# A change to a kernel

A Trainium2 kernel in Tile for eight cores. Each change is traced through the code before it is run; then its result is given, and at the end why.

## The inputs

From the reference program:

~~~python
kernel_name = 'mk_xattn_seq_d2_seqx_r2_433d2f'
~~~

The reference program's inputs, by name, type and shape, before any split over the cores:

~~~text
x: bfloat16 [4, 1024, 512]
ctx_1024: bfloat16 [4, 1024, 512]
L0_xattn_Wq1: bfloat16 [16, 512, 32]
L0_xattn_Wk1: bfloat16 [16, 512, 32]
L0_xattn_Wv1: bfloat16 [16, 512, 32]
L0_xattn_Wq2: bfloat16 [16, 512, 32]
L0_xattn_Wk2: bfloat16 [16, 512, 32]
L0_xattn_Wv2: bfloat16 [16, 512, 32]
L0_xattn_ln1_g: bfloat16 [512]
L0_xattn_ln1_b: bfloat16 [512]
L0_xattn_ln2_g: bfloat16 [512]
L0_xattn_ln2_b: bfloat16 [512]
L0_xattn_ln3_g: bfloat16 [512]
L0_xattn_ln3_b: bfloat16 [512]
L0_xattn_fc1_w: bfloat16 [512, 512]
L0_xattn_fc1_b: bfloat16 [512]
L0_xattn_fc2_w: bfloat16 [512, 512]
L0_xattn_fc2_b: bfloat16 [512]
~~~

## The kernel

This version passes the check below. Parts that the changes do not touch are left out, as marked.

~~~python
import numpy as np
import ml_dtypes
import concourse.bass as bass
import concourse.tile as tile
from concourse import mybir
from concourse.masks import make_identity
from concourse.libnrt import PhysicalAddress, get_dma_mask_from_physical, logical_to_physical_core_id
from concourse.kernels.custom_comms.operand import DstId, remote_transfer
BF = mybir.dt.bfloat16
F32 = mybir.dt.float32
ALU = mybir.AluOpType
ACTF = mybir.ActivationFunctionType
AX = mybir.AxisListType
H, D, DK, S, B = 16, 512, 32, 1024, 4
EPS = 1e-5
NPT = 12
PVLAG = 7
GROUPS = [list(range(8))]
SCALE = 1.0 / np.sqrt(32.0)
SAFE_LO, SAFE_HI = 1e-25, 1e30
def input_shard_spec():
    four = (("core_a", "core_b"), None, None)
    return {"x": four, "ctx_1024": four}
# ... lines 24 to 45 left out
def kernel(tc, ins, outs):
    nc = tc.nc
    x, ctx = ins["x"], ins["ctx_1024"]
    W = {k: ins["L0_xattn_" + k] for k in (
# ... lines 50 to 63 left out
    PE, ACT, DVE, POOL = (mybir.EngineType.PE, mybir.EngineType.Activation,
                          mybir.EngineType.DVE, mybir.EngineType.Pool)
    with ExitStack() as es:
        cp = es.enter_context(tc.tile_pool(name="const", bufs=1))
        big = es.enter_context(tc.tile_pool(name="big", bufs=1))
        stg = es.enter_context(tc.tile_pool(name="stg", bufs=3))
        ptp = es.enter_context(tc.tile_pool(name="pt", bufs=NPT))
        wk = es.enter_context(tc.tile_pool(name="wk", bufs=2))
        sm = es.enter_context(tc.tile_pool(name="sm", bufs=3))
        psp = es.enter_context(tc.tile_pool(name="ps", bufs=1, space=bass.MemoryType.PSUM))
        es.enter_context(tc.manual_schedule(engines={PE, ACT, DVE, POOL, mybir.EngineType.SP}))
        def bank(b, shape, dtype=F32):
            two = int(np.prod(shape[1:])) * (2 if dtype == BF else 4) > 2048
            return psp.tile(shape, dtype, name="bk%d%s" % (b, "w" if two else ""), offset=2048 * b)
# ... lines 78 to 93 left out
        x_sb = big.tile([128, 8, D], BF, name="x_sb", tag="A")
        xv = x[0].rearrange("(j p two) d -> two p j d", p=64, two=2)
        def load_x(j):
            nc.sync.dma_start(out=x_sb[0:64, j:j + 4, :], in_=xv[bass.ds(par, 1)].squeeze(0)[:, j:j + 4])
            (nc.sync if j else nc.scalar).dma_start(out=x_sb[64:128, j:j + 4, :], in_=xv[bass.ds(npar, 1)].squeeze(0)[:, j:j + 4])
        load_x(0)
        tbl = cp.tile([128, 1], F32, name="tbl")
        nc.vector.memset(tbl[:], 0.0)
        nc.scalar.activation(tbl[:], tbl[:], ACTF.Exp)
        def load_half(name, eng, pool, dst=None, which=None):
            t = pool.tile([128, 8, 4, DK], BF, name="wst" if pool is stg else "w_" + name) if dst is None else dst
            wv = W[name].rearrange("(c h) (p j) k -> c p h (j k)", c=2, p=128)
            eng.dma_start(out=t[:].rearrange("p h j k -> p h (j k)") if dst is None else t,
                          in_=wv[bass.ds(par if which is None else which, 1)].squeeze(0))
            return t
        def relayout(dst, src, eng=None):
            (eng or nc.vector).tensor_copy(dst.rearrange("p j (h k) -> p h j k", k=DK), src)
        wk1n, wq1n = [stg.tile([128, 8, 4, DK], BF, name="wst") for _ in range(2)]
# ... lines 112 to 119 left out
        x0T = cp.tile([128, 4], BF, name="x0T")
        nc.sync.dma_start(out=x0T[:], in_=x[0, 0].rearrange("(p j) -> p j", p=128))
        diag = cp.tile([128, 2, 128], BF, name="diag")
        nc.sync.dma_start(out=diag[:], in_=diag_d[bass.ds(par, 1)].squeeze(0).rearrange("p q a i -> p q (a i)"))
        tidx = cp.tile([128, 8], F32, name="tidx")
        nc.sync.dma_start(out=tidx[:], in_=tidx_d[bass.ds(par, 1)].squeeze(0))
        ctx_sb = big.tile([128, 2, 4, D], BF, name="ctx_sb")
# ... lines 127 to 129 left out
        xo = big.tile([128, 4, D], BF, name="xo")
# ... lines 131 to 134 left out
        wq2n = stg.tile([128, 16, 4, DK], BF, name="wst")
# ... lines 136 to 138 left out
        for nme in ("fc1_w", "fc2_w"):
            t = stg.tile([128, 4, D], BF, name="wst")
            nc.sync.dma_start(out=t[:], in_=W[nme].rearrange("(c p) i -> p c i", p=128))
            fcn.append(t)
        tidx2 = cp.tile([128, 8], F32, name="tidx2")
        nc.sync.dma_start(out=tidx2[:], in_=tidx2_d[:, :])
        cols = cp.tile([128, 5, 4], BF, name="cols")
        for i, (nme, pat) in enumerate((("fc1_b", "(c p) -> p c"), ("ln2_g", "(c p) -> p c"), ("ln2_b", "(c p) -> p c"),
                                        ("ln3_g", "(p c) -> p c"), ("ln3_b", "(p c) -> p c"))):
            nc.sync.dma_start(out=cols[:, i, :], in_=W[nme].rearrange(pat, p=128))
        bc = {}
        for nme in ("ln1_g", "ln1_b", "ln2_g", "ln2_b", "fc2_b", "ln3_g", "ln3_b"):
            t = cp.tile([128, D], BF, name="bc_" + nme)
            nc.sync.dma_start(out=t[:], in_=W[nme][:].partition_broadcast(128))
            bc[nme] = t
        ident = cp.tile([128, 128], BF, name="ident")
        make_identity(nc, ident[:])
        ones = cp.tile([128, 128], BF, name="ones")
        nc.vector.memset(ones[:], 1.0)
        mhalf = cp.tile([128, 1], F32, name="mhalf")
        nc.vector.memset(mhalf[:], -0.5)
        ndiag = cp.tile([128, 2, 128], BF, name="ndiag")
        zeros = cp.tile([128, 248], BF, name="zeros")
        nc.gpsimd.memset(zeros[:], 0.0)
        colf = cp.tile([128, 5, 4], F32, name="colf")
        def vcopy(o, i):
            nc.vector.tensor_copy(o, i)
        def acopy(o, i):
            nc.scalar.copy(o, i)
        K1T = big.tile([128, 2, S], BF, name="K1T")
        Q1T = big.tile([128, 2, 2, 512], BF, name="Q1T")
        V1 = big.tile([128, 8, 8, 33], BF, name="V1")
        xT = big.tile([128, 4, S], BF, name="xT", tag="E")
        wk1 = big.tile([128, 4, 256], BF, name="wk1")
        wq1 = big.tile([128, 4, 256], BF, name="wq1")
        wk2 = big.tile([128, 4, 256], BF, name="wk2")
        wq2 = big.tile([128, 4, 512], BF, name="wq2")
        ctxT = big.tile([128, 4, S], BF, name="ctxT")
        V2 = [big.tile([128, 8, 8, 33], BF, name="V2_%d" % i) for i in range(2)]
        lens = cp.tile([128, 2, H], F32, name="lens")
        dnx = [0]
        def dn(shape, dtype=F32):
            dnx[0] = 1 if ring[1] == 3 else dnx[0] ^ 1
            return bank(6 + dnx[0], shape, dtype)
        ring = [0, 2]
        def next_sc(shape):
            t = bank(2 * (ring[0] % ring[1]), shape)
            ring[0] += 1
            return t
        def qcols(k, qs):
            return xT[:, k, :].rearrange("p (j two i) -> p j two i", two=2, i=64)[:, :, qs, :]
        def projT(dst, w, chunk, rhs_of_k, cpy, b=None):
            ps = dn([128, 512]) if b is None else bank(b, [128, 512])
            for k in range(4):
                nc.tensor.matmul(ps[:], w[:, k, 128 * chunk:128 * chunk + 128], rhs_of_k(k),
                                 start=(k == 0), stop=(k == 3))
            cpy(dst, ps[:])
        def k1_half(chunk, half, cpy=vcopy, b=None):
            projT(K1T[:, chunk, half * 512:(half + 1) * 512], wk1, chunk,
                  lambda k: xT[:, k, half * 512:(half + 1) * 512], cpy, b)
        def q1_part(chunk, qs, part, cpy=vcopy, b=None):
            ps = dn([128, 256]) if b is None else bank(b, [128, 256])
            for k in range(4):
                v = xT[:, k, :].rearrange("p (j two i) -> p j two i", two=2, i=64)
                nc.tensor.matmul(ps[:], wq1[:, k, 128 * chunk:128 * chunk + 128], v[:, 4 * part:4 * part + 4, qs, :],
                                 start=(k == 0), stop=(k == 3))
            cpy(Q1T[:, qs, chunk, 256 * part:256 * part + 256], ps[:])
        def q1_set(chunk, qs, cpy=vcopy, b=None):
            projT(Q1T[:, qs, chunk, :], wq1, chunk, lambda k: qcols(k, qs), cpy, b)
        def vproj2(dst, w, src, t, cpy=vcopy, b=None):
            ps = dn([128, 2, 256]) if b is None else bank(b, [128, 2, 256])
            for i in range(2):
                for k in range(4):
                    nc.tensor.matmul(ps[:, i, :], src[:, k, (t + i) * 128:(t + i + 1) * 128], w[:, :, k, :],
                                     start=(k == 0), stop=(k == 3))
            cpy(dst[:, t:t + 2, :, 0:32], ps[:].rearrange("p t (h k) -> p t h k", k=32))
        def block_q0(q0, name, n):
            bd = cp.tile([128, n, 4], BF, name="bd_" + name)
            nc.vector.memset(bd[:], 0.0)
            for j in range(4):
                vcopy(bd[32 * j:32 * j + 32, :, j], q0[32 * j:32 * j + 32, :])
            return bd
        def row0_energy(ps, kt, bd, n):
            for t in range(8):
                for ch in range(n):
                    nc.tensor.matmul(ps[:, t, 4 * ch:4 * ch + 4], kt(ch)[:, t * 128:(t + 1) * 128],
                                     bd[:, ch, :], start=True, stop=True)
        def row0_count(ps, n, m1):
            nz = sm.tile([128, 8, H], F32, name="nz")[:, :, 0:n]
            nc.vector.tensor_scalar(nz, ps[:], 0.0, None, op0=ALU.not_equal)
            if m1 is not None:
                nc.vector.tensor_tensor(nz, nz, m1.unsqueeze(2).broadcast_to([128, 8, n]), op=ALU.mult)
            cnt = sm.tile([128, H], F32, name="cnt")[:, 0:n]
            nc.vector.tensor_reduce(cnt, nz.rearrange("p t h -> p h t"), axis=AX.X, op=ALU.add)
            cntb = sm.tile([128, H], BF, name="cntb")[:, 0:n]
            vcopy(cntb, cnt)
            return cntb
        def allsum(cntb, n, b=None):
            pl = dn([128, n]) if b is None else bank(b, [128, n])
            nc.tensor.matmul(pl[:], ones[:], cntb, start=True, stop=True)
            return pl
        def len_mask(pl, n, tix, ln):
            vcopy(ln, pl[:])
            vm = sm.tile([128, 8, H], F32, name="vm")[:, :, 0:n]
            nc.vector.tensor_tensor(vm, tix[:].unsqueeze(2).broadcast_to([128, 8, n]),
                                    ln.unsqueeze(1).broadcast_to([128, 8, n]), op=ALU.is_lt)
            return vm
        def mask_v(V, vm, h0, n, eng):
            eng.tensor_tensor(V[:, :, h0:h0 + n, :], V[:, :, h0:h0 + n, :],
                              vm.unsqueeze(3).broadcast_to([128, 8, n, 33]), op=ALU.mult)
        nc.gpsimd.memset(V1[:, :, :, 32], 1.0)
        nc.gpsimd.memset(V2[0][:, :, :, 32], 1.0)
        def x_tile(j, cpy):
            ps = bank((6, 7, 4, 5)[j % 4], [128, 4, 128], BF)
            for k in range(4):
                nc.tensor.transpose(ps[:, k, :], x_sb[:, j, k::4], ident[:])
            cpy(xT[:, :, j * 128:(j + 1) * 128], ps[:])
        warm = bank(0, [128, 248])
        for _ in range(18):
            nc.tensor.matmul(warm[:], zeros[:, 0:128], zeros[:], start=True, stop=True)
        for j in range(4):
            x_tile(j, acopy if j % 2 else vcopy)
# ... lines 261 to 265 left out
        def start2():
            vproj2(V1, wv1, xT, 2, vcopy, 5)
            x_tile(4, vcopy)
            x_tile(5, vcopy)
            x_tile(6, acopy)
            x_tile(7, vcopy)
            relayout(wk1[:, :, 128:256], wk1n[:, 4:8])
            relayout(wq1[:, :, 128:256], wq1n[:, 4:8])
            k1_half(1, 0, acopy, 6)
            q1_part(1, 1, 0, vcopy, 4)
        q0ps = bank(5, [128, 2])
        q0 = cp.tile([128, 2], BF, name="q0")
        m0 = cp.tile([128, 4], F32, name="m0")
        def phase1_gen():
            vproj2(V1, wv1, xT, 4, vcopy)
            for ch in range(2):
                for k in range(4):
                    nc.tensor.matmul(q0ps[:, ch:ch + 1], wq1[:, k, 128 * ch:128 * ch + 128], x0T[:, k:k + 1],
                                     start=(k == 0), stop=(k == 3))
            vcopy(q0[:], q0ps[:])
# ... lines 286 to 305 left out
            for k in range(4):
                ps = dn([128, S], BF)
                for j in range(8):
                    nc.tensor.transpose(ps[:, j * 128:(j + 1) * 128], ctx_sb[:, j // 4, j % 4, k::4], ident[:])
                (acopy if k == 1 else vcopy)(ctxT[:, k, :], ps[:])
                if k == 1:
# ... lines 312 to 324 left out
            for t in range(0, 8, 2):
                vproj2(V2[0], wv2, ctxT, t, vcopy)
                yield
                if t == 0:
                    q1_part(0, 0, 1)
                    q1_part(1, 0, 1, acopy)
                    yield
            pair_exchange([(K2T[1], K2T[0]), (V2[1][:], V2[0][:])])
            yield
        fT = [big.tile([128, 4, D], BF, name="fT%d" % n) for n in range(2)]
        def fc_gen():
            for n in range(2):
                for i in range(4):
                    ps = bank(7, [128, 512], BF)
                    for o in range(4):
                        nc.tensor.transpose(ps[:, o * 128:(o + 1) * 128], fcn[n][:, o, i * 128:(i + 1) * 128], ident[:])
                    vcopy(fT[n][:, i, :], ps[:])
                    yield
        def step(g, n=1):
            for _ in range(n):
                if next(g, "end") == "end":
                    return False
            return True
        K2all = big.tile([128, 2, 2, S], BF, name="K2all", tag="A")
        K2T = [K2all[:, i] for i in range(2)]
        z1 = big.tile([128, 4, D], F32, name="z1", tag="C")
        zo = big.tile([128, 4, 256], F32, name="zo")
        zx = big.tile([128, 4, 256], BF, name="zx")
        zr = [big.tile([128, 2, 256], BF, name="zr%d" % i) for i in range(2)]
        Dall = big.tile([128, 2, 4, H], F32, name="Dall")
        pend = []
        pvt = {}
        def burst1(qs, m, ch, js, on_pe):
            d = 64 if js[0] == 2 * m + 1 else 0
            n = 128 * len(js)
            tiles = [next_sc([128, 2, 512]) for p in range(2)]
            masked = d and on_pe
            if masked:
                for r in range(4):
                    nc.tensor.matmul(tiles[r // 2][:, r % 2, 64:192], ident[:], ndiag[:, qs, :], start=True, stop=False,
                                     skip_group_check=True)
            for i, j in enumerate(js):
                o = d if i == 0 else 0
                for r in range(4):
                    nc.tensor.matmul(tiles[r // 2][:, r % 2, 128 * i + o:128 * i + 128],
                                     K1T[32 * r:32 * r + 32, ch, j * 128:(j + 1) * 128],
                                     Q1T[32 * r:32 * r + 32, qs, ch, m * 128 + o:m * 128 + 128],
                                     start=not masked, stop=True, skip_group_check=True)
            pts = []
            for p in range(2):
                pt = ptp.tile([128, 2, 512], BF, name="pt")
                if d:
                    nc.gpsimd.memset(pt[:, :, 0:64], 0.0)
                nc.scalar.activation(pt[:, :, d:n], tiles[p][:, :, d:n], ACTF.Exp, scale=SCALE)
                if d and not on_pe:
                    nc.gpsimd.tensor_tensor(pt[:, :, 64:192], pt[:, :, 64:192],
                                            diag[:, qs].unsqueeze(1).broadcast_to([128, 2, 128]), op=ALU.mult)
                pts.append(pt)
            pend.append((qs, m, ch, js, pts))
        units = []
        for qs, m in ((1, 0), (1, 1), (0, 0), (0, 1), (1, 2), (1, 3), (0, 2), (0, 3)):
            for ch in range(2):
                if m < 2:
                    units.append((qs, m, ch, [1, 0] if m == 0 else [3, 2, 0, 1]))
                else:
                    units.append((qs, m, ch, [0, 1, 2] if m == 2 else [0, 1, 2, 3]))
                    units.append((qs, m, ch, [5, 4, 3] if m == 2 else [7, 6, 4, 5]))
        def add_own(m, z1):
            cs = bass.ds(co, 256)
            nc.vector.scalar_tensor_tensor(z1[:, m, cs], zo[:, m, :], m0[:, m:m + 1], xo[:, m, cs],
                                           op0=ALU.mult, op1=ALU.add)
        def add_recv(m, z1):
            cs = bass.ds(cn, 256)
            nc.vector.scalar_tensor_tensor(z1[:, m, cs], zr[m // 2][:, m % 2, :], m0[:, m:m + 1], xo[:, m, cs],
                                           op0=ALU.mult, op1=ALU.add)
        co = nc.snap(par * 256)
        cn = nc.snap(npar * 256)
        def pv1(qs, m, ch, js, pts, late):
            first, last = js[0] in (0, 1, 3), js[0] == 2 * m + 1
            if ch == 0 and first:
                pvt[0] = bank(6 if late else 4 + m % 2, [128, 8, 33])
            pv = pvt[0]
            for r in range(4):
                for i, j in enumerate(js):
                    nc.tensor.matmul(pv[:, 4 * ch + r, :], pts[r // 2][:, r % 2, i * 128:(i + 1) * 128],
                                     V1[:, j, 4 * ch + r, :], start=(ch == 0 and r == 0 and first and i == 0),
                                     stop=(last and i == len(js) - 1), skip_group_check=True)
            if ch == 1 and last:
                dv = Dall[:, 0, m, 8 * qs:8 * qs + 8]
                vcopy(dv, pv[:, :, 32])
                ri = sm.tile([128, 8], F32, name="ri")
                nc.vector.reciprocal(ri[:], dv)
                nc.vector.tensor_tensor((zx if qs else zo)[:, m, :].rearrange("p (h k) -> p h k", k=32),
                                        pv[:, :, 0:32], ri[:].unsqueeze(2).broadcast_to([128, 8, 32]), op=ALU.mult)
                if qs == 0:
                    add_own(m, z1)
        def ln_stats(y, st=None):
            if st is None:
                st = sm.tile([128, 6], F32, name="st")
                nc.vector.bn_stats(st[:], y)
            mv = sm.tile([128, 2], F32, name="mv")
            nc.vector.bn_aggr(mv[:], st[:])
            rs = sm.tile([128, 1], F32, name="rs")
            nc.vector.tensor_scalar(mv[:, 1:2], mv[:, 1:2], EPS, None, op0=ALU.add)
            nc.gpsimd.tensor_tensor(rs[:], mv[:, 1:2], mhalf[:], op=ALU.pow)
            return mv, rs
        def ln_apply(o, y, mv, rs, g, b):
            nc.vector.scalar_tensor_tensor(y, y, mv[:, 0:1], g, op0=ALU.subtract, op1=ALU.mult)
            nc.vector.scalar_tensor_tensor(o, y, rs[:], b, op0=ALU.mult, op1=ALU.add)
        def gain_bias(o, xh, g, b, eng):
            t = wk.tile([128, D], F32, name="gb")
            eng.tensor_tensor(t[:], xh[:], g, op=ALU.mult)
            eng.tensor_tensor(o, t[:], b, op=ALU.add)
        def transpose4(src_bf, strided, b):
            n = 4 // len(b)
            pss = [bank(x, [128, n, 128], BF) for x in b]
            for k in range(4):
                s = src_bf[:, k::4] if strided else src_bf[:, k * 128:(k + 1) * 128]
                nc.tensor.transpose(pss[k // n][:, k % n, :], s, ident[:])
            return [pss[k // n][:, k % n, :] for k in range(4)], pss
        def evac_gb(srcs, ig, name, engs):
            xt = wk.tile([128, 4, 128], BF, name=name)
            for k in range(4):
                if engs[k] == "A":
                    nc.scalar.activation(xt[:, k, :], srcs[k], ACTF.Identity, scale=colf[:, ig, k:k + 1],
                                         bias=colf[:, ig + 1, k:k + 1])
                else:
                    nc.vector.tensor_scalar(xt[:, k, :], srcs[k], colf[:, ig, k:k + 1], colf[:, ig + 1, k:k + 1],
                                            op0=ALU.mult, op1=ALU.add)
            return xt
        x1b = big.tile([128, 4, D], BF, name="x1b")
        mine = cp.tile([128, 8], BF, name="mine")
        m1o = cp.tile([128, 4], F32, name="m1o")
        Q2T = [big.tile([128, 4, 128], BF, name="Q2T%d" % i) for i in range(4)]
        def ln1(m, zt=None):
            zt = z1 if zt is None else zt
            mv, rs = ln_stats(zt[:, m, :])
            ln_apply(x1b[:, m, :], zt[:, m, :], mv, rs, bc["ln1_g"][:], bc["ln1_b"][:])
        def q2a(m):
            _, (ps,) = transpose4(x1b[:, m, :], True, [7])
            xt = wk.tile([128, 4, 128], BF, name="xt")
            vcopy(xt[:], ps[:])
            return xt
        def q2b(m, xt, cpy, b=7):
            ps = bank(b, [128, 512])
            for ch in range(4):
                for k in range(4):
                    nc.tensor.matmul(ps[:, ch * 128:(ch + 1) * 128], wq2[:, k, 128 * ch:128 * ch + 128], xt[:, k, :],
                                     start=(k == 0), stop=(k == 3))
            cpy(Q2T[m][:], ps[:].rearrange("p (c t) -> p c t", c=4))
        def max_m1(m):
            nc.vector.tensor_reduce(m1o[:, m:m + 1], x1b[:, m, :], axis=AX.X, op=ALU.max, apply_absolute_value=True)
        def find_m1():
            nc.vector.tensor_scalar(m1o[:], m1o[:], 0.0, None, op0=ALU.is_gt)
        def k2ch(ch):
            return K2T[ch // 2][:, ch % 2]
        bb = cp.tile([128, 4, D], BF, name="bb")
        every = cp.tile([128, 8, 8], BF, name="every")
        m1k = cp.tile([128, 8], F32, name="m1k")
        def share_row0(with_m1):
            if with_m1:
                vcopy(mine[:, 0:4], m1o[:])
            else:
                nc.vector.memset(mine[:, 0:4], 1.0)
            vcopy(mine[:, 4:8], Q2T[0][:, :, 0])
            with tc.collective(replica_groups=GROUPS, shared_outs=[every[:]], sems=1) as cc:
                (recv,) = cc.sems
                inc = cc.remote_dma_broadcast_einops(every[:], mine[:], remote_sem=recv, repeat="R p f -> S p R f")
                cc.wait_inc(recv, inc, acquire=[every[:]])
        def cross_lens_gen(with_m1):
            sel = cp.tile([128, 2, 8], BF, name="sel")
            vcopy(sel[:], every[:].rearrange("p (b c) f -> p b c f", c=2)[:, bass.ds(bat, 1)].squeeze(1))
            vcopy(m1k[:].rearrange("p (c m) -> p c m", c=2), sel[:, :, 0:4])
            q02 = cp.tile([128, 2, 2], BF, name="q02")
            q0v = sel[:, 0, 4:8].rearrange("p (a c) -> p a c", a=2)
            vcopy(q02[:, 0, :], q0v[:, bass.ds(par, 1)].squeeze(1))
            vcopy(q02[:, 1, :], q0v[:, bass.ds(npar, 1)].squeeze(1))
            bd2 = block_q0(q02[:].rearrange("p a c -> p (a c)"), "q2", 4)
            yield
            ps = bank(7, [128, 8, H])
            row0_energy(ps, k2ch, bd2, 4)
            cb = row0_count(ps, H, m1k[:] if with_m1 else None)
            yield
            pl = allsum(cb, H, 7)
            vm2 = len_mask(pl, H, tidx2, lens[:, 1, :])
            if not with_m1:
                for g, eng in ((0, nc.vector), (1, nc.gpsimd), (2, nc.gpsimd), (3, nc.gpsimd)):
                    if g == 2:
                        yield
                    mask_v(V2[g // 2], vm2[:, :, 4 * g:4 * g + 4], 4 * (g % 2), 4, eng)
            yield
        def keep_warm(n):
            for _ in range(n):
                nc.tensor.matmul(pv2t[0][:, 264:512], ident[:], zeros[:], start=False, stop=True, skip_group_check=True)
        z2s = {}
        st2s = {}
        mids = []
        pv2t = [None]
        def burst2(m, ch, half):
            tiles = [next_sc([128, 2, 4, 128]) for _ in range(2)]
            kt = k2ch(ch)
            for tt in range(4):
                t = half * 4 + tt
                for r in range(4):
                    nc.tensor.matmul(tiles[r // 2][:, r % 2, tt, :], kt[32 * r:32 * r + 32, t * 128:(t + 1) * 128],
                                     Q2T[m][32 * r:32 * r + 32, ch, :], start=True, stop=True)
            pts = []
            for p in range(2):
                pt = ptp.tile([128, 2, 4, 128], BF, name="pt")
                nc.scalar.activation(pt[:], tiles[p][:], ACTF.Exp, scale=SCALE)
                pts.append(pt)
                while p == 0 and mids:
                    mids.pop(0)()
            pend.append((m, ch, half, pts))
        def pv2(m, ch, half, pts):
            if ch % 2 == 0 and half == 0:
                pv2t[0] = bank(6, [128, 512])
            pv = pv2t[0][:, 0:264].rearrange("p (h k) -> p h k", k=33)
            for r in range(4):
                for tt in range(4):
                    t = half * 4 + tt
                    hh = 4 * (ch % 2) + r
                    nc.tensor.matmul(pv[:, hh, :], pts[r // 2][:, r % 2, tt, :], V2[ch // 2][:, t, hh, :],
                                     start=(hh == 0 and t == 0), stop=(t == 7), skip_group_check=True)
            if ch % 2 == 1 and half == 1:
                oc = ch // 2
                if oc == 0:
                    z2s[m] = wk.tile([128, D], F32, name="z2")
                ri = sm.tile([128, 8], F32, name="ri2")
                nc.vector.reciprocal(ri[:], pv[:, :, 32])
                zz = wk.tile([128, 8, 32], F32, name="zz")
                nc.vector.tensor_tensor(zz[:], pv[:, :, 0:32], ri[:].unsqueeze(2).broadcast_to([128, 8, 32]), op=ALU.mult)
                dsl = Dall[:, 1, m, 8 * oc:8 * oc + 8]
                if m < 3:
                    vcopy(dsl, pv[:, :, 32])
                add2(m, oc, zz[:].rearrange("p h k -> p (h k)"))
                if m == 3:
                    vcopy(dsl, pv[:, :, 32])
        def add2(m, oc, zz):
            cs = bass.ds(cn if oc else co, 256)
            nc.vector.tensor_tensor(z2s[m][:, cs], zz, x1b[:, m, cs], op=ALU.add)
            if oc == 0:
                st2s[m] = wk.tile([128, 2, 6], F32, name="st2")
            nc.vector.bn_stats(st2s[m][:, oc, :], z2s[m][:, cs])
        ga_tags = ["E", "C", "E", "C"]
        def norm(y, mv, rs):
            xh = wk.tile([128, D], BF, name="xh")
            nc.vector.tensor_scalar(xh[:], y, mv[:, 0:1], rs[:], op0=ALU.subtract, op1=ALU.mult)
            return xh
        tailcc, gas, bads = [None], [], cp.tile([128, 8, 2], BF, name="bads")
        def gather(ob, m):
            def send(cc, sem, ga):
                inc = cc.remote_dma_broadcast_einops(ga[:], ob, remote_sem=sem, repeat="R p f -> S p R f")
                cc.wait_inc(sem, inc, acquire=[ga[:]])
            if tailcc[0] is not None:
                ga = tailga[m - 1]
                send(tailcc[0], tailcc[0].sems[1 + m], ga)
            else:
                ga = big.tile([128, 8, D], BF, name="ga", tag=ga_tags[m])
                with tc.collective(replica_groups=GROUPS, shared_outs=[ga[:]], sems=1) as cc:
                    send(cc, cc.sems[0], ga)
            nc.sync.dma_start(out=out.rearrange("b (m p c) d -> m p b c d", p=128, c=2)[m],
                              in_=ga[:].rearrange("p (b c) d -> p b c d", c=2))
        def post(m, tail):
            last = tail == 2
            mv, rs = ln_stats(None, st2s[m])
            yield "N2a"
            xh = norm(z2s[m][:], mv, rs)
            yield "N2b"
            srcs, _ = transpose4(xh, False, [2, 3] if last else [7])
            xt = evac_gb(srcs, 1, "xt", "AAVV" if last else "VVVV")
            x2b = wk.tile([128, D], BF, name="x2b")
            gain_bias(x2b[:], xh, bc["ln2_g"][:], bb[:, m, :], nc.gpsimd)
            yield "T1"
            hT = [wk.tile([128, 2, 128], BF, name="hT%d" % q) for q in range(2)]
            for q in range(2):
                hp = bank(1 - q, [128, 2, 128]) if last else bank(7, [128, 2, 128])
                for o in range(2):
                    for i in range(4):
                        nc.tensor.matmul(hp[:, o, :], fT[0][:, i, (2 * q + o) * 128:(2 * q + o + 1) * 128], xt[:, i, :],
                                         start=(i == 0), stop=(i == 3))
                for o in range(2):
                    if last and q == 0:
                        nc.scalar.activation(hT[q][:, o, :], hp[:, o, :], ACTF.Relu, bias=colf[:, 0, o:o + 1])
                    else:
                        nc.vector.tensor_scalar(hT[q][:, o, :], hp[:, o, :], colf[:, 0, 2 * q + o:2 * q + o + 1], 0.0,
                                                op0=ALU.add, op1=ALU.max)
                yield "F1"
            ps2 = bank(7, [128, 512])
            for o in range(4):
                nc.tensor.matmul(ps2[:], hT[o // 2][:, o % 2, :], fT[1][:, o, :], start=(o == 0), stop=(o == 3))
            y3 = wk.tile([128, D], F32, name="y3")
            nc.vector.scalar_tensor_tensor(y3[:], ps2[:], m0[:, m:m + 1], x2b[:], op0=ALU.mult, op1=ALU.add)
            mv, rs = ln_stats(y3[:])
            yield "F2"
            xh = norm(y3[:], mv, rs)
            yield "N3"
            srcs, _ = transpose4(xh, True, [0, 1] if last else [7])
            xt3 = evac_gb(srcs, 3, "xt3", ("VVVV", "AAAA", "AAVV")[tail])
            x3 = wk.tile([128, D], BF, name="x3")
            if tail != 1:
                gain_bias(x3[:], xh, bc["ln3_g"][:], bc["ln3_b"][:], nc.gpsimd)
            yield "T3"
            nm = [sm.tile([128, 1], F32, name="nm%d" % i) for i in range(2)]
            pr = [wk.tile([128, 512], BF, name="pr%d" % i) for i in range(2)]
            rsum = [sm.tile([128, 1], F32, name="rsum%d" % i) for i in range(2)]
            if tail:
                b0 = 4 if tail == 1 else 2
            else:
                b0 = 2 * (ring[0] % 3)
                ring[0] += 1
            s1s = []
            for half in range(2):
                s1 = bank(b0 + half, [128, 512])
                s1s.append(s1)
                for k in range(4):
                    nc.tensor.matmul(s1[:], xt3[:, k, :], ctxT[:, k, half * 512:half * 512 + 512],
                                     start=(k == 0), stop=(k == 3))
                if tail != 1:
                    nc.vector.tensor_reduce(nm[half][:], s1[:], axis=AX.X, op=ALU.max, negate=True)
            if tail == 1:
                yield "S1"
                for half in range(2):
                    nc.vector.tensor_reduce(nm[half][:], s1s[half][:], axis=AX.X, op=ALU.max, negate=True)
            nc.vector.tensor_tensor(nm[0][:], nm[0][:], nm[1][:], op=ALU.min)
            def exps():
                for half in range(2):
                    nc.scalar.activation(pr[half][:], s1s[half][:], ACTF.Exp, bias=nm[0][:], accum_out=rsum[half][:])
            if tail:
                if last:
                    for _ in range(6):
                        nc.tensor.matmul(bank(7, [128, 512])[:, 0:248], ident[:], zeros[:], start=True, stop=True)
                else:
                    yield "max"
                    gain_bias(x3[:], xh, bc["ln3_g"][:], bc["ln3_b"][:], nc.gpsimd)
                exps()
            else:
                mids.append(exps)
            yield "S"
            pT = [wk.tile([128, 4, 128], BF, name="pT%d" % i) for i in range(2)]
            rr = sm.tile([128, 1], F32, name="rr")
            if tail == 0:
                pst = bank(7, [128, 2, 4, 128], BF)
                psts = [pst[:, half] for half in range(2)]
            else:
                psts = [bank(((6, 4), (0, 1))[tail - 1][half], [128, 4, 128], BF)[:] for half in range(2)]
            for half in range(2):
                for t in range(4):
                    nc.tensor.transpose(psts[half][:, t, :], pr[half][:, t * 128:(t + 1) * 128], ident[:])
                if tail:
                    (acopy if tail == 1 or half else vcopy)(pT[half][:], psts[half])
            if tail == 0:
                for half in range(2):
                    vcopy(pT[half][:], psts[half])
            nc.vector.tensor_tensor(rr[:], rsum[0][:], rsum[1][:], op=ALU.add)
            nc.vector.reciprocal(rr[:], rr[:])
            yield "PT"
            if tail == 2:
                cc = tailcc[0]
                ohs = [wk.tile([128, 256], BF, name="oh") for c in range(2)]
                ps3s = [bank(4 + c, [128, 256]) for c in range(2)]
                for half in range(2):
                    for c in range(2):
                        for t in range(4):
                            nc.tensor.matmul(ps3s[c][:], pT[half][:, t, :], ctx_sb[:, half, t, c * 256:c * 256 + 256],
                                             start=(half == 0 and t == 0), stop=(half == 1 and t == 3))
                incs = []
                for c in range(2):
                    cs = slice(c * 256, c * 256 + 256)
                    nc.vector.scalar_tensor_tensor(ohs[c][:], ps3s[c][:], rr[:], x3[:, cs], op0=ALU.mult, op1=ALU.add)
                    incs.append(cc.remote_dma_broadcast_einops(gas[c][:], ohs[c][:], remote_sem=cc.sems[c],
                                                               repeat="R p f -> S p R f"))
                for c in range(2):
# ... lines 698 to 704 left out
            ob = wk.tile([128, D], BF, name="ob")
            ps3 = bank((7, 5)[tail] if m != 1 else 2 * (ring[0] % 3), [128, 512])
            for t in range(8):
                if t == 4:
                    yield "Va"
                nc.tensor.matmul(ps3[:], pT[t // 4][:, t % 4, :], ctx_sb[:, t // 4, t % 4, :],
                                 start=(t == 0), stop=(t == 7))
            yield "Vb"
            nc.vector.scalar_tensor_tensor(ob[:], ps3[:], rr[:], x3[:], op0=ALU.mult, op1=ALU.add)
            yield "O"
            gather(ob[:], m)
            yield "G"
        flagi = cp.tile([128, 1], mybir.dt.int32, name="flagi")
        def flag_gen():
            lo = sm.tile([128, 128], F32, name="lo")
            dfl = Dall[:].rearrange("p a m h -> p (a m h)")
            hi = sm.tile([128, 128], F32, name="hi")
# ... lines 722 to 726 left out
            okm = sm.tile([128, 1], F32, name="okm")
            nc.vector.tensor_reduce(okm[:], lo[:], axis=AX.X, op=ALU.min)
            bad = cp.tile([128, 2], BF, name="bad")
# ... lines 730 to 734 left out
            fps = bank(6, [128, 16])
            nc.tensor.matmul(fps[:], ones[:], bads[:].rearrange("p r f -> p (r f)"), start=True, stop=True)
            fm = sm.tile([128, 1], F32, name="fm")
            nc.vector.tensor_reduce(fm[:], fps[:], axis=AX.X, op=ALU.max)
# ... lines 739 to 746 left out
        for sl, u in enumerate(units):
# ... lines 748 to 750 left out
            if sl == 0:
                start2()
            step(bg, STEPS1[sl])
            if 16 <= sl < 21:
                step(fcg)
            if sl >= 21:
                step(lensg)
            while len(pend) > (LAG1 if sl < 17 else max(2, 21 - sl)):
                late = sl >= RING3
                pv1(*pend.pop(0), late)
            if 4 <= sl < 8:
                junk = wk.tile([128, D], BF, name="xh")
                nc.scalar.activation(junk[:], xo[:, sl - 4, :], ACTF.Abs, accum_out=m0[:, sl - 4:sl - 3])
            if sl == 8:
                nc.gpsimd.tensor_scalar(ndiag[:], diag[:], -1.0, 1e30, op0=ALU.add, op1=ALU.mult)
                nc.vector.tensor_scalar(m0[:], m0[:], 0.0, None, op0=ALU.is_gt)
            if sl == 9:
                pair_exchange([(zr[0][:], zx[:, 0:2])])
            if sl == 18:
                pair_exchange([(zr[1][:], zx[:, 2:4])])
            if sl in (13, 14):
                xh1 = norm(z1[:, sl - 13, :], *lnst)
            if sl in (12, 13):
                add_recv(sl - 12, z1)
                lnst = ln_stats(z1[:, sl - 12, :])
            if sl in (13, 14):
                gain_bias(x1b[:, sl - 13, :], xh1, bc["ln1_g"][:], bc["ln1_b"][:], nc.gpsimd)
            if sl in (17, 19):
                xt_ = q2a((sl - 17) // 2)
            if sl in (18, 20):
                q2b((sl - 18) // 2, xt_, acopy)
            if sl == 18:
                share_row0(False)
        while step(bg):
            pass
        rest, pend[:] = pend[:], []
        def early_gen():
            for sl in range(14):
                if sl in (1, 4):
                    m = 2 + sl // 4
                    add_recv(m, z1)
                    lnst = ln_stats(z1[:, m, :])
                if sl in (2, 5):
                    m = 2 + sl // 4
                    ln_apply(x1b[:, m, :], z1[:, m, :], *lnst, bc["ln1_g"][:], bc["ln1_b"][:])
                if sl in (4, 7):
                    xt = q2a(2 + sl // 7)
                if sl in (6, 9):
                    q2b(2 + (sl - 6) // 3, xt, vcopy, 7)
                if sl in (2, 3, 5):
                    step(fcg)
                if 5 <= sl < 9:
                    m = sl - 5
                    nc.gpsimd.tensor_scalar(bb[:, m, :], bc["fc2_b"][:], m0[:, m:m + 1], None, op0=ALU.mult)
                    nc.gpsimd.tensor_tensor(bb[:, m, :], bb[:, m, :], bc["ln2_b"][:], op=ALU.add)
                if sl in (3, 6, 7, 8):
                    max_m1({3: 0, 6: 1, 7: 2, 8: 3}[sl])
                if sl == 13:
                    find_m1()
                yield
        bg = early_gen()
        plan = {}
        for m, slots in enumerate(((9.5, 10, 11.5, 12.5, 13, 14.5, 16, 17, 18, 20, 21.5, 22.5, 22.5, 22.5),
                                   (17.5, 18, 19.5, 20.5, 21, 23, 24, 25, 26, 28),
                                   (25.5, 26, 27.5, 28.5, 29, 30, 31.5))):
            for st in slots:
                plan.setdefault(st, []).append(m)
        chain = [post(m, t) for m, t in enumerate((0, 0, 1, 2))]
        for sl in range(32):
            burst2(sl // 8, (sl % 8) // 2, sl % 2)
            if sl == 0:
                for u in rest:
                    pv1(*u, True)
                step(lensg)
            if sl in (9, 11, 15, 16, 17, 19, 24, 25, 27):
                keep_warm(4)
            for m in plan.get(sl, ()):
                step(chain[m])
            step(bg)
            lag = 2 if sl >= 4 else 4
            while len(pend) > (lag if sl < 30 else 1):
                pv2(*pend.pop(0))
            for m in plan.get(sl + 0.5, ()):
                step(chain[m])
        step(bg)
        step(chain[1])
        while pend:
            pv2(*pend.pop(0))
        fl = flag_gen()
        tailga = [big.tile([128, 8, D], BF, name="ga", tag=ga_tags[m]) for m in (1, 2)]
        gas += [big.tile([128, 8, 256], BF, name="ga256_%d" % c, tag="G%d" % c) for c in range(2)]
        with tc.collective(replica_groups=GROUPS, sems=5,
                           shared_outs=[g[:] for g in tailga + gas] + [bads[:]]) as tailcc[0]:
            for who in (3,
                        2,
                        3,
                        1,
                        2,
                        1, 1,
                        3,
                        2,
                        3, 3,
                        2,
                        3,
                        fl,
                        2,
                        2, 2,
                        3,
                        2, 2,
                        3,
                        3,
                        fl,
                        3,
                        3,
                        fl):
                step(who if who is fl else chain[who])
        tailcc[0] = None
        def attn_max(e, pen, qt, kt, vt, tkey, lim, mrow, z, mk):
            ps = bank(0, [128, S])
            for half in range(2):
                nc.tensor.matmul(ps[:, half * 512:(half + 1) * 512], qt, kt[:, half * 512:(half + 1) * 512],
                                 start=True, stop=True)
            nc.vector.tensor_scalar(pen[:], tkey[:], lim, -3e38, op0=ALU.is_gt, op1=ALU.mult)
            if mrow is None:
                nc.vector.tensor_tensor(e[:], ps[:], pen[:], op=ALU.add)
            else:
                nc.vector.tensor_tensor(e[:], ps[:], mrow[:], op=ALU.mult)
                nc.vector.tensor_tensor(e[:], e[:], pen[:], op=ALU.add)
            nm = sm.tile([128, 1], F32, name="nm")
            nc.vector.tensor_reduce(nm[:], e[:], axis=AX.X, op=ALU.max, negate=True)
            nc.vector.tensor_scalar(nm[:], nm[:], float(SCALE), None, op0=ALU.mult)
            P = ptp.tile([128, S], BF, name="pt")
            den = sm.tile([128, 1], F32, name="rsum")
            nc.scalar.activation(P[:], e[:], ACTF.Exp, bias=nm[:], scale=SCALE, accum_out=den[:])
            pst = bank(7, [128, S], BF)
            for t in range(8):
                nc.tensor.transpose(pst[:, t * 128:(t + 1) * 128], P[:, t * 128:(t + 1) * 128], ident[:])
            PT = ptp.tile([128, S], BF, name="pt")
            vcopy(PT[:], pst[:])
            po = bank(6, [128, 33])
            for t in range(8):
                nc.tensor.matmul(po[:], PT[:, t * 128:(t + 1) * 128], vt(t), start=(t == 0), stop=(t == 7))
            nc.vector.reciprocal(den[:], den[:])
            nc.vector.tensor_scalar(z, po[:, 0:32], den[:], mk, op0=ALU.mult, op1=ALU.mult)
        flag = nc.values_load(flagi[0:1, 0:1], min_val=0, max_val=128)
        with tc.If(flag > 0):
            lenm = sm.tile([128, 2, H], F32, name="lenm")
            tq = sm.tile([128, 2, 4], F32, name="tq")
            nc.sync.dma_start(out=tq[:], in_=tq_d[bass.ds(par, 1)].squeeze(0))
            tkey = stg.tile([128, S], F32, name="wst")
            pen = stg.tile([128, S], F32, name="wst")
            mrow = stg.tile([128, S], F32, name="wst")
            e = big.tile([128, S], F32, name="e_max", tag="E")
            nc.sync.dma_start(out=tkey[:], in_=tkey_d[bass.ds(par, 1), :].squeeze(0).partition_broadcast(128))
            nc.vector.tensor_scalar(lenm[:, 0, 0:8], lens[:, 0, 0:8], -1.0, None, op0=ALU.add)
            z1s = big.tile([128, 4, D], F32, name="z1", tag="C")
            ga_tags[:] = "CCCC"
            for qs in (1, 0):
                for m in range(4):
                    for h in range(8):
                        ch, r = h // 4, h % 4
                        lim = sm.tile([128, 1], F32, name="nm1")
# ... lines 913 to 930 left out
            for t in range(8):
                dg = wk.tile([128, 128], BF, name="xh")
                nc.vector.tensor_scalar(dg[:], ident[:], m1k[:, t:t + 1], None, op0=ALU.mult)
                nc.tensor.matmul(ps[:, t * 128:(t + 1) * 128], ones[:], dg[:], start=True, stop=True)
            vcopy(mrow[:], ps[:])
            for t in range(0, 8, 2):
                vproj2(V2[0], wv2, ctxT, t, vcopy, 4)
            pair_exchange([(V2[1][:], V2[0][:])])
            for v in V2:
                nc.vector.tensor_tensor(v[:, :, :, 0:32], v[:, :, :, 0:32],
                                        m1k[:].unsqueeze(2).unsqueeze(3).broadcast_to([128, 8, 8, 32]), op=ALU.mult)
            nc.sync.dma_start(out=tkey[:], in_=tkey_d[2, :].partition_broadcast(128))
            nc.vector.tensor_scalar(lenm[:, 1, :], lens[:, 1, :], -1.0, None, op0=ALU.add)
            for m in range(4):
                z2s[m] = wk.tile([128, D], F32, name="z2")
                for oc in range(2):
                    zz = wk.tile([128, 8, 32], F32, name="zz")
                    for h in range(8):
                        ch, r = 2 * oc + h // 4, h % 4
                        attn_max(e, pen, Q2T[m][32 * r:32 * r + 32, ch, :],
                                 k2ch(ch)[32 * r:32 * r + 32], lambda t: V2[oc][:, t, h, :], tkey,
                                 lenm[:, 1, 8 * oc + h:8 * oc + h + 1], mrow, zz[:, h, :], m1o[:, m:m + 1])
                    add2(m, oc, zz[:].rearrange("p h k -> p (h k)"))
                g = post(m, 0)
                while step(g):
                    while mids:
                        mids.pop(0)()
~~~

## The check

Each version is built for the chip and then run in the instruction-level simulator with its race detector on. The run must end, and the outputs must be finite and agree with the reference within bounds. A version can fail by a data race, a semaphore race, a deadlock, NaN or inf, wrong values, a read of memory that it has not written, or a refusal by the build. The simulator fills memory that was never written with NaN and refuses most reads of bytes that still belong to an earlier tile. Tile gives a tile its slot at its first write; tiles of one tag take their slots in the order in which the code first writes them, while other ready work may be reordered; a deadlock over slots is found when the kernel is built.

## Change 1, to the kernel above

~~~diff
--- before.py
+++ after.py
@@ -520,22 +520,17 @@
         st2s = {}
         mids = []
         pv2t = [None]
-        def burst2(m, ch, half):
-            tiles = [next_sc([128, 2, 4, 128]) for _ in range(2)]
+        def burst2(m, ch, half, p, pts):
+            tile_ = next_sc([128, 4, 2, 128])
             kt = k2ch(ch)
-            for tt in range(4):
-                t = half * 4 + tt
+            for tt in range(2):
+                t = half * 4 + 2 * p + tt
                 for r in range(4):
-                    nc.tensor.matmul(tiles[r // 2][:, r % 2, tt, :], kt[32 * r:32 * r + 32, t * 128:(t + 1) * 128],
+                    nc.tensor.matmul(tile_[:, r, tt, :], kt[32 * r:32 * r + 32, t * 128:(t + 1) * 128],
                                      Q2T[m][32 * r:32 * r + 32, ch, :], start=True, stop=True)
-            pts = []
-            for p in range(2):
-                pt = ptp.tile([128, 2, 4, 128], BF, name="pt")
-                nc.scalar.activation(pt[:], tiles[p][:], ACTF.Exp, scale=SCALE)
-                pts.append(pt)
-                while p == 0 and mids:
-                    mids.pop(0)()
-            pend.append((m, ch, half, pts))
+            pt = ptp.tile([128, 4, 2, 128], BF, name="pt")
+            nc.scalar.activation(pt[:], tile_[:], ACTF.Exp, scale=SCALE)
+            pts.append(pt)
         def pv2(m, ch, half, pts):
             if ch % 2 == 0 and half == 0:
                 pv2t[0] = bank(6, [128, 512])
@@ -544,7 +539,7 @@
                 for tt in range(4):
                     t = half * 4 + tt
                     hh = 4 * (ch % 2) + r
-                    nc.tensor.matmul(pv[:, hh, :], pts[r // 2][:, r % 2, tt, :], V2[ch // 2][:, t, hh, :],
+                    nc.tensor.matmul(pv[:, hh, :], pts[tt // 2][:, r, tt % 2, :], V2[ch // 2][:, t, hh, :],
                                      start=(hh == 0 and t == 0), stop=(t == 7), skip_group_check=True)
             if ch % 2 == 1 and half == 1:
                 oc = ch // 2
@@ -635,6 +630,8 @@
                 ring[0] += 1
             s1s = []
             for half in range(2):
+                if tail == 0 and half:
+                    yield "Sa"
                 s1 = bank(b0 + half, [128, 512])
                 s1s.append(s1)
                 for k in range(4):
@@ -810,22 +807,27 @@
                 yield
         bg = early_gen()
         plan = {}
-        for m, slots in enumerate(((9.5, 10, 11.5, 12.5, 13, 14.5, 16, 17, 18, 20, 21.5, 22.5, 22.5, 22.5),
-                                   (17.5, 18, 19.5, 20.5, 21, 23, 24, 25, 26, 28),
+        for m, slots in enumerate(((9.5, 10, 11.5, 12.5, 13, 14, 16, 16.5, 17.5, 18, 20, 21, 22, 22, 22.5),
+                                   (17.5, 18, 18.5, 19.5, 20.5, 23, 24, 24.5, 25.5, 26, 28),
                                    (25.5, 26, 27.5, 28.5, 29, 30, 31.5))):
             for st in slots:
                 plan.setdefault(st, []).append(m)
         chain = [post(m, t) for m, t in enumerate((0, 0, 1, 2))]
         for sl in range(32):
-            burst2(sl // 8, (sl % 8) // 2, sl % 2)
+            unit, pts = (sl // 8, (sl % 8) // 2, sl % 2), []
+            burst2(*unit, 0, pts)
+            if sl in (9, 11, 15, 16, 17, 19, 24, 25, 27):
+                keep_warm(4)
+            for m in plan.get(sl, ()):
+                step(chain[m])
+            burst2(*unit, 1, pts)
+            pend.append((*unit, pts))
+            while mids:
+                mids.pop(0)()
             if sl == 0:
                 for u in rest:
                     pv1(*u, True)
                 step(lensg)
-            if sl in (9, 11, 15, 16, 17, 19, 24, 25, 27):
-                keep_warm(4)
-            for m in plan.get(sl, ()):
-                step(chain[m])
             step(bg)
             lag = 2 if sl >= 4 else 4
             while len(pend) > (lag if sl < 30 else 1):
~~~

### Trace

1. The diff, hunk by hunk.
- `burst2` is split by `p`. One `next_sc([128, 4, 2, 128])` F32 tile per call replaces two `[128, 2, 4, 128]` tiles. Matmuls write `tile_[:, r, tt, :]`, with t = half*4 + 2*p + tt. Exp writes a `pt` of `[128, 4, 2, 128]`. The append to `pend` and the `mids` drain leave the function.
- `pv2` reads `pts[tt // 2][:, r, tt % 2, :]`.
- `post` gains `yield "Sa"` before half 1 when tail is 0.
- The `plan` rows for m = 0 and m = 1 each gain one slot and move others.
- The main loop calls `burst2` twice, with `keep_warm` and the plan steps in between, and then runs the `mids` drain.

2. Values through the new layout. Call p=0 covers tt 0, 1 (t = half*4 + 0, 1). Call p=1 covers t = half*4 + 2, 3. `pv2` with tt=0 reads pts[0][:, r, 0], tt=1 reads pts[0][:, r, 1], tt=2 reads pts[1][:, r, 0], and tt=3 reads pts[1][:, r, 1]. Each is the exponential for the same t and head that `V2[ch // 2][:, t, hh, :]` uses. `pts` holds two entries when `pend.append((*unit, pts))` runs. The index mapping is right for slots 0, 17 and 31 alike.

3. Size and ring. A score tile is 4*2*128*4 = 4096 B, two banks, as before, so `bank` takes the same "w" name. A slot still takes two ring entries. The `pt` tile is 4*2*128*2 = 2048 B, unchanged in bytes, and two per slot come from the same 12 slots. No space grows.

4. Where does each r land inside the two banks? Before, `tiles[r // 2][:, r % 2, tt, :]` had a stride of 4*128*4 = 2048 B over r % 2, so r = 0, 1, 2, 3 lay in four different banks. Now the stride over r is 2*128*4 = 1024 B. For a tile at bank 0, r=0 holds bytes 0-1023, r=1 holds 1024-2047, r=2 holds 2048-3071, and r=3 holds 3072-4095. So r=0 and r=1 share bank 0, and r=2 and r=3 share bank 1.

5. Does that sharing matter? The operands are `kt[32 * r:32 * r + 32, ...]` and `Q2T[m][32 * r:32 * r + 32, ch, :]`, so K is 32 and r starts at partition 0, 32, 64 or 96. The Trainium skill's TensorE page derives the row tile from the start partition, so these are four distinct row tiles whose matmuls run concurrently, starting about 4 ns apart. Output M is 128, so every quadrant of the bank is written. On the first trip r=0, tt=0 writes bank 0 bytes 0-511, and the next instruction, r=1, tt=0, writes bank 0 bytes 1024-1535. Nothing stands between them: no evacuation, no wait and no intervening user of row group 0.

6. Can queue order close it? The PSUM page of the Trainium skill says that different row tiles cannot access the same bank at once, that software must synchronise them, and that this pair raises `PSUM_COLLISION` at four or more fp32 columns; here each matmul has 128. In Tile, two TensorE instructions get queue order only, which is expressly not enough across row tiles. Both writes go to disjoint columns of one tile, and no data dependency adds a wait either. The suspicion stands, and it recurs at every t step of every call: r=2 and r=3 meet in the second bank in the same way.

7. Is this already present elsewhere in the kernel? `burst1` writes `tiles[r // 2][:, r % 2, ...]` of `[128, 2, 512]`, where r % 2 steps 2048 B, one bank per row tile. `row0_energy` and the projections use full K of 128. `attn_max` uses 32-row operands, but one r at a time, with its bank read by VectorE before the next head. So the sharing is new with this hunk.

8. The has_written side: each score matmul is `start=True, stop=True`, so nothing accumulates, and a clear by a neighbour in the bank costs no value.

9. `yield "Sa"` and the ring. For m=0 the 15 slots give N2a 9.5, N2b 10, T1 11.5, F1 12.5, F1 13, F2 14, N3 16, T3 16.5, Sa 17.5, S 18, PT 20, Va 21, Vb 22, O 22, G 22.5. At Sa `ring[0]` has advanced by one for b0. The p=0 call of slot 18 takes the next entry, S fills b0 + 1, the p=1 call takes the one after, and then `mids` emits the exps that read both banks. The p=0 call of slot 19 comes round to b0 only after those reads are traced, so Tile orders it. For m=1, Sa is at 25.5 and S at 26, with the same spacing.

10. Step count for m=1: eleven slots end at PT on 28. The later `step(chain[1])` is Va, and the tail list's three 1 entries are Vb, O and G. The count agrees.

11. Bank 7. The m=0 accumulator `ps3` spans 21 to 22 and is read at O on 22. The m=1 F1 steps fall at 19.5 and 20.5, and its F2 at 23, so they lie outside that span. For m=1, PT at 28 is evacuated in that step before m=2 takes bank 7 at 28.5. These close.

12. `z2s` readiness: at slot 9 the lag of 2 pops unit 7, completing m=0 before the 9.5 step; slot 17 does likewise for m=1. `keep_warm` still writes columns 264:512 of the live `pv2t[0]`. In the fallback, `post(m, 0)` drains `mids` after each yield, so the extra yield is harmless.

13. Weighing. The schedule, ring and indices hold. The layout of `tile_` puts row tiles 0 and 1, and 2 and 3, into one bank with back-to-back unsynchronised writes from slot 0 onward. The forecast is a PSUM bank conflict between concurrent TensorE writes, met at the first `burst2`.

Verdict before the run: it fails with a data race (chance of passing: 7 in 100).

### Result

The version failed with a data race.

~~~text
concourse.bass_interp.WorkerRaceCondition: Worker process crashed during simulation: 1 (exit code 1), 2 (exit code 1), 3 (exit code 1), 4 (exit code 1), 5 (exit code 1), 6 (exit code 1), 7 (exit code 1), 8 (exit code 1)
Worker 1 raised bass_rust.PsumBankConflict: PSUM bank conflict (core 0): PE WRITE(bk2w_2238) and the earlier PE WRITE(bk2w_2238) both use PSUM bank 2, partitions 0-31, and nothing orders them: the earlier instruction is PE instruction #1922 and engine PE is only synchronized with PE instructions through #1814. PSUM collision: two Tensor Engine matmuls from different row tiles (stationary operands at SBUF partitions 0 and 32, tiling mode 32x128) write the same PSUM bank quadrant (partitions 0-127 and 0-127) without ordering. The PE array runs different row tiles of one tiling mode concurrently; [cut]
Prior Instruction I-2239 :  PE Matmult wait:S[Activation_88]>=64 out=[dt.float32@bk2w_2238_set:[[1024, 128], [1, 128]]] in=[dt.bfloat16@Q2T0_383_set:[[512, 32], [1, 128]], dt.bfloat16@K2all_341_set:[[4096, 32], [1, 128]]] start_tensor_calc=True stop_tensor_calc=True tile_size=(32, 128) tile_position=(0, 0) ldweights=False  layer=timed_kernel
Current Instruction I-2240 :  PE Matmult out=[dt.float32@bk2w_2238_set+256:[[1024, 128], [1, 128]]] in=[dt.bfloat16@Q2T0_383_set+16384:[[512, 32], [1, 128]], dt.bfloat16@K2all_341_set+131072:[[4096, 32], [1, 128]]] start_tensor_calc=True stop_tensor_calc=True tile_size=(32, 128) tile_position=(32, 0) ldweights=False  layer=timed_kernel
Prior Instruction Traceback:
File "kernel.py", line 818, in kernel
burst2(*unit, 0, pts)
File "kernel.py", line 529, in burst2
nc.tensor.matmul(tile_[:, r, tt, :], kt[32 * r:32 * r + 32, t * 128:(t + 1) * 128],
~~~

## Trying a fix

Steps 4 to 6 found this: I-2239 (`tile_position=(0, 0)`) and I-2240 (`(32, 0)`, output `+256`) both write bank 2 of `bk2w_2238`. A repair can give each row tile its own bank; splitting the calls by pairs of `r` does so within one ring entry.

~~~diff
--- before.py
+++ after.py
@@ -522,12 +522,12 @@
         pv2t = [None]
         def burst2(m, ch, half, p, pts):
-            tile_ = next_sc([128, 4, 2, 128])
+            tile_ = next_sc([128, 2, 4, 128])
             kt = k2ch(ch)
-            for tt in range(2):
-                t = half * 4 + 2 * p + tt
-                for r in range(4):
-                    nc.tensor.matmul(tile_[:, r, tt, :], kt[32 * r:32 * r + 32, t * 128:(t + 1) * 128],
+            for tt in range(4):
+                t = half * 4 + tt
+                for r in (2 * p, 2 * p + 1):
+                    nc.tensor.matmul(tile_[:, r % 2, tt, :], kt[32 * r:32 * r + 32, t * 128:(t + 1) * 128],
                                      Q2T[m][32 * r:32 * r + 32, ch, :], start=True, stop=True)
-            pt = ptp.tile([128, 4, 2, 128], BF, name="pt")
+            pt = ptp.tile([128, 2, 4, 128], BF, name="pt")
             nc.scalar.activation(pt[:], tile_[:], ACTF.Exp, scale=SCALE)
             pts.append(pt)
@@ -540,5 +540,5 @@
                     t = half * 4 + tt
                     hh = 4 * (ch % 2) + r
-                    nc.tensor.matmul(pv[:, hh, :], pts[tt // 2][:, r, tt % 2, :], V2[ch // 2][:, t, hh, :],
+                    nc.tensor.matmul(pv[:, hh, :], pts[r // 2][:, r % 2, tt, :], V2[ch // 2][:, t, hh, :],
                                      start=(hh == 0 and t == 0), stop=(t == 7), skip_group_check=True)
             if ch % 2 == 1 and half == 1:
~~~

Each `r` now fills 4 * 128 * 4 = 2048 B, one whole bank, so the two row tiles of a call never share one; the next use of that bank waits for the exponential. `pv2` reads `pts[r // 2]` to match. Tile sizes, two ring entries per slot and both interleaved calls stay. The remaining risk is a fault in the moved plan slots or the `Sa` split that the conflict hid; the spans of banks 7 and `b0` appear to close. Chance of passing: 88 in 100.

The patched version passed the check.

The run confirms that the conflict is gone and that the moved plan slots and the `Sa` split hold beside the patch; no hunk was tested alone, and the patched version was not run on a chip. The patch cures the fault and adds no wait. It gives up the split of a call by `t`: each call now covers four `t` for two row tiles.

## Why change 1 failed

The deciding rule is in the message and in the Trainium skill's PSUM page: TensorE queue order does not order two row tiles of one tiling mode, and these must not access one bank on the same 32-partition quadrant at once. Before the change, `[128, 2, 4, 128]` with `r % 2` gave each row tile a bank of its own.

A chip would be harmed: the page measures error 1004 for this pairing at four or more fp32 columns (this kernel on a chip: not run).

The trace in hindsight. The forecast was right, for the right cause. Steps 4 to 6 decided it.

False, step 5: "On the first trip r=0, tt=0 writes bank 0 bytes 0-511". The message shows bank 2; step 4 had taken bank 0 only as an example. The bytes, counted from the tile's start, and the conclusion stand.

Incomplete, step 11: "before m=2 takes bank 7 at 28.5". F1 of m=2 does take bank 7 at 28.5, but the step leaves out an earlier use. For m=2 `tail` is 1, so T1 calls `transpose4` with `[7]` at 27.5. That step evacuates it through `evac_gb`, before PT of m=1 at 28, so the place still closes.

No step named a second fault. The patched version's pass fits steps 9 to 12 but settles nothing about a chip. No deciding step rested on left-out lines.

To carry over. When a change reshapes a PSUM tile filled by matmuls from different row tiles of one tiling mode (here 32-row operands), recompute the byte step between row tiles: if two of them write one 2 KiB bank on a shared 32-partition quadrant, TensorE queue order alone does not protect the writes.
